# A change to a kernel

A Trainium2 kernel in Tile. Each change is traced through the code before it is run; then its result is given, and at the end why.

## The inputs

The reference program's inputs, by name, type and shape:

~~~text
x: float32 [4, 56, 56, 256]
L0_conv_wq: float32 [256, 256]
L0_conv_bq: float32 [256]
L0_conv_wk: float32 [256, 256]
L0_conv_bk: float32 [256]
L0_conv_wv: float32 [256, 256]
L0_conv_bv: float32 [256]
L0_conv_wo: float32 [256, 256]
L0_conv_bo: float32 [256]
L1_conv_global_feat: float32 [8, 256]
L1_conv_pos: float32 [8, 1024, 3]
L1_conv_W_adj: float32 [256, 256]
L1_conv_W_aff: float32 [256, 256]
L1_conv_b_aff: float32 [256]
L1_conv_ln_gamma: float32 [256]
L1_conv_ln_beta: float32 [256]
L2_conv_w_qkv: float32 [256, 768]
L2_conv_b_qkv: float32 [768]
L2_conv_w_proj: float32 [256, 256]
L2_conv_b_proj: float32 [256]
L2_conv_rpb0: float32 [4, 13, 13]
L2_conv_rpb1: float32 [4, 13, 13]
L3_conv_qkv_weight: float32 [768, 256]
L3_conv_qkv_bias: float32 [768]
L3_conv_proj_weight: float32 [256, 256]
L3_conv_proj_bias: float32 [256]
L3_conv_rel_bias_table: float32 [169, 8]
L3_conv_rel_index: int32 [2401]
~~~

## The kernel

This version passes the check below. Parts that the changes do not touch are left out, as marked.

~~~python
from contextlib import ExitStack
import numpy as np
import concourse.bass as bass
import concourse.tile as tile
from concourse import mybir
from concourse._compat import with_exitstack
from concourse.masks import make_identity
FP = mybir.dt.float32
I32 = mybir.dt.int32
AF = mybir.ActivationFunctionType
ALU = mybir.AluOpType
AX = mybir.AxisListType
PSUM = bass.MemoryType.PSUM
NIMG = 4
S = 56
T = S * S
C = 256
P = 128
CC = C // P
HD = 32
NH = 8
SCALE = HD ** -0.5
NCH = 7
CH = T // NCH
QT = 112
NT = T // QT
PAD = S + 6
KP = 2 * PAD
G2 = S // 2
WN = 49
WC = 8 * WN
# ... lines 32 to 38 left out
TR = 7
NB0 = S // TR
BT = TR * S
COLS = (0, 16, 28, 40, 56)
NTC = 4
# ... lines 44 to 51 left out
def row_runs(k0, nk, n):
    at = 0
    while at < nk:
        r, c = divmod(k0 + at, n)
        rows = (nk - at) // n if c == 0 else 1
        cols = n if c == 0 and rows else min(n - c, nk - at)
        rows = max(rows, 1)
# ... lines 59 to 68 left out
    out, at = {}, 0
# ... lines 70 to 78 left out
    out, at = {}, 0
# ... lines 80 to 85 left out
def _constants():
# ... lines 87 to 99 left out
    for (a, b), (y0, (x0, x1), (r0, nr), (c0, n), nk, second, at) in types.items():
# ... lines 101 to 110 left out
    rows = np.array([[1, 1], [0, 1], [1, 0]], f)
# ... lines 112 to 141 left out
def fused_blocks(ctx: ExitStack, tc: tile.TileContext, d: dict):
# ... lines 143 to 197 left out
    with tc.tile_pool(name="setup", bufs=1) as sp:
# ... lines 199 to 226 left out
        NR = 169
# ... lines 228 to 235 left out
        hot = sp.tile([P, 2, WN, 98], FP, name="hot")
# ... lines 237 to 253 left out
        for ty in range(4):
# ... lines 255 to 291 left out
    def attend(pool, width, head, units, po, sums):
        q, k, mask, v = units
# ... lines 294 to 307 left out
            at = pool.tile([KP, 4 * QT], FP, tag="at", name="at", bufs=3)
# ... lines 309 to 331 left out
    def out_project(w, bias, attn, g):
        for m in range(CC):
            pm = project(w, m * P, lambda h: attn[:, h, :], CH)
            xs = xT[:, m, g * CH:(g + 1) * CH]
# ... lines 336 to 338 left out
    def layer0():
        with tc.tile_pool(name="l0", bufs=1) as big, tc.tile_pool(name="l0w", bufs=2) as pool:
# ... lines 341 to 369 left out
            mask = m0.to_broadcast([QT, 2, 8 * PAD])
# ... lines 371 to 393 left out
    def layer1():
        with tc.tile_pool(name="l1", bufs=1) as big, tc.tile_pool(name="l1w", bufs=2) as pool:
# ... lines 396 to 447 left out
                    at = pool.tile([QT, 4 * QT], FP, tag="at", name="at1", bufs=3)
# ... lines 449 to 482 left out
    def layer2():
        with tc.tile_pool(name="l2", bufs=1) as big, tc.tile_pool(name="l2w", bufs=2) as pool:
# ... lines 485 to 489 left out
            def by_class(dst, src, act, first):
                rows = src.shape[1] // (2 * S)
# ... lines 492 to 537 left out
            for g in range(NCH):
# ... lines 539 to 549 left out
                for i in range(4):
# ... lines 551 to 582 left out
                    for head in range(4, 8, 2):
                        attend(pool, 8 * S, head, (
# ... lines 585 to 587 left out
                            [(u * QT, n, lambda h, slot=slot, n=n: v2[:n, a, b, slot, (h - 4) * HD:(h - 3) * HD])
                             for u, (slot, n) in enumerate(vt2)],
# ... lines 590 to 598 left out
    def layer3(store_rows):
        with tc.tile_pool(name="l3", bufs=1) as big, tc.tile_pool(name="l3w", bufs=2) as pool:
            gst = group_stats(big)
            for wr in range(8):
                rows = [(0, 7, 7 * wr + 3)] if wr < 7 else [(0, 4, S - 4), (4, 3, 0)]
                def pieces(win, h):
                    for i0, n, r0 in rows:
                        img = xT[:, h, r0 * S:(r0 + n) * S].rearrange("p (r c) -> p r c", c=S)
                        yield (win[:, 0:7, i0:i0 + n, :].rearrange("p w i j -> p i w j"),
                               img[:, :, 3:52].rearrange("p r (w j) -> p r w j", j=7))
                        yield win[:, 7, i0:i0 + n, 0:4], img[:, :, 52:56]
                        yield win[:, 7, i0:i0 + n, 4:7], img[:, :, 0:3]
# ... lines 611 to 633 left out
                sums = pool.tile([98, 4, NH], FP, tag="sums", name="sums3")
                ty = 2 * (wr == 7)
                for head in range(0, NH, 2):
# ... lines 637 to 646 left out
                    nc.vector.tensor_tensor(
                        lg[:, :, 0:3, :], sv[:, :, 0:3, :],
                        mk[:, ty].rearrange("p j (o k) -> p j o k", o=1).to_broadcast([98, 2, 3, 98]), ALU.add)
                    nc.vector.tensor_tensor(lg[:, :, 3, :], sv[:, :, 3, :], mk[:, ty + 1], ALU.add)
# ... lines 651 to 660 left out
                        at = pool.tile([98, WC], FP, tag="at", name="at3", bufs=3)
# ... lines 662 to 676 left out
                for _, n, r0 in rows:
                    store_rows(r0, n)
    for b in range(NIMG):
        def store_rows(r0, n):
            nc.sync.dma_start(out=out[b].rearrange("(h p) t -> p h t", p=P)[:, :, r0 * S:(r0 + n) * S],
                              in_=xT[:, :, r0 * S:(r0 + n) * S])
            if b + 1 < NIMG:
                load_rows(b + 1, r0, n)
        layer0()
# ... lines 686 to 689 left out
def direct_blocks(ctx: ExitStack, tc: tile.TileContext, d: dict, watch):
# ... lines 691 to 695 left out
    stream_of = [[d["x"][b] for b in range(NIMG)]]
    stream_of += [[dram.tile([C, T], FP, name=f"x{l}_{b}") for b in range(NIMG)] for l in range(1, 4)]
    stream_of += [[d["out"][b] for b in range(NIMG)]]
# ... lines 699 to 719 left out
        return ps.tile(shape, FP, tag=tag, name="ps_" + tag, bufs=bufs)
# ... lines 721 to 727 left out
    parts_of = [NCH, NB0, NCH, 2 * NSB]
    raw = [[const.tile([P, CC, n, 6], FP, name=f"st{l}_{b}") for b in range(NIMG)] for l, n in enumerate(parts_of)]
    stats, pending = {}, []
    seen_parts = {}
    def add_stats(l, b, i, x):
        if l < 4:
            for h in range(CC):
                nc.vector.bn_stats(out=raw[l][b][:, h, i, :], in_=x[:, h, :])
            seen_parts[l, b] = seen_parts.get((l, b), 0) + 1
# ... lines 737 to 762 left out
    def step_stats():
        if pending:
            pending.pop(0)()
    def known(l, b):
        while (l, b) not in stats:
            pending.pop(0)()
# ... lines 769 to 784 left out
    def value_tiles(v, a, c, n, xn, w, bias, dst):
# ... lines 786 to 788 left out
        mine = sizes[2 * a:2 * a + 2]
        for j, k in enumerate(mine):
# ... lines 791 to 794 left out
        for k in sorted(set(mine)):
            js = [j for j, kj in enumerate(mine) if kj == k]
# ... lines 797 to 808 left out
    def attend_quads(pool, units):
        def logits(w):
# ... lines 811 to 813 left out
            for u, (k, q, *_) in enumerate(w["pieces"]):
# ... lines 815 to 819 left out
            nc.scalar.activation(ev[1], s[1][:nk, :, :nu * nq], AF.Exp, accum_out=w.get("sum"))
            nc.vector.tensor_tensor(ev[0], s[0][:nk, :, :nu * nq], w["mask"].to_broadcast([nk, 2, nu * nq]), ALU.add)
            nc.scalar.activation(ev[0], ev[0], AF.Exp)
            nc.gpsimd.tensor_tensor(ev[1], ev[1], w["emask"].to_broadcast([nk, 2, nu * nq]), ALU.mult)
        def products(w):
            nk, nq = w["nk"], w["nq"]
            for k in range(2):
                for u, (_, _, v, start, stop) in enumerate(w["pieces"]):
# ... lines 828 to 832 left out
        held, done = None, no_step
        for w in units:
            logits(w)
            done()
            w["fill"]()
            if held:
                products(held)
                done = held["done"]
            held = w
        done()
        products(held)
        held["done"]()
    def attend_pairs(pool, units):
        def logits(w):
# ... lines 847 to 850 left out
            for i, (k, q, _) in enumerate(w["quads"]):
# ... lines 852 to 855 left out
            for a in range(2):
# ... lines 857 to 859 left out
                if a == 0:
                    nc.vector.tensor_tensor(parts(ev), parts(sv), w["mask"], ALU.add)
# ... lines 862 to 865 left out
                w["e"].append(e)
# ... lines 867 to 873 left out
        def products(w):
            nk, nq = w["nk"], w["nq"]
            for k in range(2):
                for i, (_, _, v) in enumerate(w["quads"]):
# ... lines 878 to 883 left out
                                start=(u == 0), stop=(u == 1 - k))
        held = None
        for w in units:
            logits(w)
            if held:
                both(held)
            w["fill"]()
            if held:
                products(held)
                held["done"]()
            held = w
# ... lines 895 to 906 stand in the diff
    hr = lambda j: slice(j * HD, (j + 1) * HD)
    def layer0(early, big, pool, brief):
        types, width = tile_types()
        xs, looks = {}, {}
        def load(r, held=xs, tag="x"):
            b, g = divmod(r, NCH)
            held[r] = brief.tile([P, CC, CH], FP, tag=tag, name="x0", bufs=3 if tag == "x" else 4)
            nc.sync.dma_start(out=held[r], in_=tokens_of(0, b, g * CH, CH))
        def first_look(r):
            add_stats(0, *divmod(r, NCH), looks.pop(r))
        q = {(0, i): brief.tile([P, CC, BT], FP, tag="q", name="q0", bufs=6) for i in range(3)}
        for r in (3, 4, 5, 6, 0, 1, 2):
            load(r, *(() if r < 3 else (looks, "xs")))
            if r < 3:
                add_stats(0, 0, r, xs[r])
            else:
                first_look(r)
# ... lines 924 to 934 left out
        vd = [dram.tile([T, C], FP, name=f"vd0_{b}") for b in range(NIMG)]
        xns, attns, ahead = {}, {}, []
        def prepare(r):
            c = r % NCH
            xn = xns[r] = brief.tile([P, CC, CH + P // 2], FP, tag="xn", name="xn0")
            x = xs.pop(r)
            at = left(c, CH)
            for h in range(CC):
                normalise(xn[:, h, at:at + CH], x[:, h, :], known(0, r // NCH), h)
            if at:
                end = left(c - 1, CH) + CH
                nc.scalar.copy(xn[:, :, :at], ahead[0][:, :, end - at:end])
            ahead[:] = [xn]
            if 3 < r + 2 < NIMG * NCH:
                load(r + 2)
        def project_rows(r):
            b, g = divmod(r, NCH)
            xn = xns.pop(r)
            at = left(g, CH)
            v = brief.tile([P, 4, C], FP, tag="v", name="v0", bufs=1)
            def values(a):
                value_tiles(v, a, g, CH, xn, wv, bv0, vd[b])
            def keys(m):
                pm = project(wk, m * P, lambda h: xn[:, h, at:at + CH], CH)
                rows = pm.rearrange("p (r c) -> p r c", c=S)
                for i in range(NTC):
                    c0, n = key_range(*COLS[i:i + 2])
                    dst = (kE if i in (0, NTC - 1) else kI)[:, m, i // 2, 8 * g:8 * (g + 1), :]
                    nc.scalar.activation(dst, rows[:, :, c0:c0 + n], AF.Identity, bias=bk0[:, m:m + 1])
            def queries(m):
                pm = project(wq, m * P, lambda h: xn[:, h, at:at + CH], CH)
                y = 8 * g
                while y < 8 * (g + 1):
                    i, y1 = y // TR, min((y // TR + 1) * TR, 8 * (g + 1))
                    if (b, i) not in q:
                        q[b, i] = brief.tile([P, CC, BT], FP, tag="q", name="q0", bufs=6)
                    nc.scalar.activation(q[b, i][:, m, (y - TR * i) * S:(y1 - TR * i) * S],
# ... lines 972 to 978 stand in the diff
            (r0, _), (x0, x1) = key_range(TR * g, TR * (g + 1)), COLS[t:t + 2]
            _, _, (_, nr), _, nk, second, at = types[ty]
            c0, n = key_range(x0, x1)
            nq = TR * (x1 - x0)
            kk = (kE if t in (0, NTC - 1) else kI)[:, :, t // 2].rearrange("p q r c -> p q (r c)")
            qq = q[b, g].rearrange("p q (r c) -> p q r c", c=S)[:, :, :, x0:x1]
            box = {}
            def gather():
                box["o"] = psum_tile("o", 2)
                box["v"] = pool.tile([P, 2, C], FP, tag="vp", name="vp0", bufs=3)
                src = vd[b][:, :]
                for u, k0 in enumerate((0, second)):
                    for p, y, x, rows, cols in row_runs(k0, nk, n):
                        nc.sync.dma_start(out=box["v"][p:p + rows * cols, u, :], in_=bass.AP(
                            src.tensor, src.offset + ((r0 + y) * S + c0 + x) * C, [[S * C, rows], [C, cols], [1, C]]))
            def finish():
                pv = box["o"][:, :4 * nq].rearrange("p (q k c) -> p q k c", q=CC, c=nq)
                rs = pool.tile([P, CC * QT], FP, tag="rs", name="rs0")[:, :CC * nq]
                rv = rs.rearrange("p (q c) -> p q c", q=CC)
                if ty == (1, 1):
                    nc.vector.reciprocal(rv, pv[:, :, 1, :])
                else:
                    nc.vector.tensor_tensor(
                        rv, pv[:, :, 1, :],
                        outside[:, 3 * ty[0] + ty[1]:3 * ty[0] + ty[1] + 1, :nq].to_broadcast([P, CC, nq]), ALU.add)
                    nc.vector.reciprocal(rv, rv)
                seen_by_row(pool, rs, NTC * r + t)
                nc.vector.tensor_tensor(
                    attns[r].rearrange("p q (r c) -> p q r c", c=S)[:, :, :, x0:x1],
                    pv[:, :, 0, :].rearrange("p q (r c) -> p q r c", c=x1 - x0),
                    rs.rearrange("p (q r c) -> p q r c", q=CC, c=x1 - x0), ALU.mult)
            def quad(hq):
                def keys(j, u):
                    k0 = r0 * n + u * second
                    return kk[hr(j), hq, k0:k0 + nk]
                return (keys, lambda j: qq[hr(j), hq],
                        lambda j, u: box["v"][:nk, u, (4 * hq + j) * HD:(4 * hq + j + 1) * HD])
            m = [m0t[:nk, a:a + 1, at:at + 2 * nq].rearrange("p (o i) c -> p o i c", o=1).to_broadcast([nk, 2, 2, 2 * nq])
                 for a in range(2)]
            return dict(quads=[quad(0), quad(1)], nk=nk, nq=nq, mask=m[0], emask=m[1], first=gather, done=finish,
                        o=lambda k, i: box["o"][:, (2 * i + k) * nq:(2 * i + k + 1) * nq])
        def project_out(r):
            b, g = divmod(r, NB0)
            x = pool.tile([P, CC, BT], FP, tag="xr", name="xr0")
            nc.sync.dma_start(out=x, in_=tokens_of(0, b, g * BT, BT))
            def step(m):
                pm = project(wo, m * P, lambda h: attns[r][:, h, :], BT)
                nc.vector.scalar_tensor_tensor(x[:, m, :], pm, bo0[:, m:m + 1], x[:, m, :], ALU.add, ALU.add)
                if m:
                    add_stats(1, b, g, x)
# ... lines 1029 to 1068 stand in the diff
        table = table_steps(*both)
        attend_pairs(pool, stream())
        for step in project_out(NIMG * NB0 - 1):
            step()
    def layer1(early, big, pool, late, next_layer):
        NB, REST = divmod(T, P)
        NC4 = NB // 4
        nonlocal m_bufs
        m_bufs = 1
        w_aff = weight(early, "waff", C)
        acc = big.tile([P, NB, C + 1], FP, name="acc")
# ... lines 1080 to 1086 left out
        def tokens(b, c, ps_a=ps_m):
# ... lines 1088 to 1091 left out
            def load():
                x = box["x0"] = early.tile([P, CC, 512], FP, tag="x", name="x1")
                if c < NC4:
                    nc.sync.dma_start(out=x[:, :, :n], in_=tokens_of(1, b, 4 * c * P, n))
                else:
                    for i in range(2):
                        nc.sync.dma_start(out=x[:, :, i * REST:(i + 1) * REST], in_=tokens_of(1, b, NB * P, REST))
                box["x"] = early.tile([P, CC, 512], FP, tag="xn", name="xn1")
# ... lines 1100 to 1103 left out
            def lengths():
# ... lines 1105 to 1107 left out
                for i, t in enumerate(tiles):
# ... lines 1109 to 1116 left out
            def values(i0):
# ... lines 1118 to 1134 left out
            return [load], [lambda h=h: normal(h) for h in range(CC)], [lambda: values(0), lengths] + [lambda i=i: values(i) for i in range(2, m, 2)] + [unit_length]
# ... lines 1136 to 1141 left out
        def logits(b, j, first, last):
            n = (last - first) * P
            s = psum_tile("s", 2)
            for h in range(CC):
                nc.tensor.matmul(s[:, :n], lhsT=xd[j][:, h, :], rhs=xnT[:, h, first * P:last * P],
# ... lines 1147 to 1155 left out
        def settle(tile):
            while open_tiles and open_tiles[0] <= tile:
                add = next((a for a in small if a[2] == -1), None)
# ... lines 1159 to 1161 left out
                else:
                    due.pop(0)[1]()
        def tick():
            nonlocal ticked
            ticked += 1
            if due and due[0][0] <= ticked:
                due.pop(0)[1]()
            elif ticks:
                ticks.pop(0)()
# ... lines 1171 to 1176 left out
        def rest_logits(q):
# ... lines 1178 to 1190 left out
            own = pool.tile([REST, REST], FP, tag="own", name="own", bufs=1)
            nc.scalar.activation(own, s[:REST, :REST], AF.Exp, scale=5.0)
            nc.gpsimd.tensor_tensor(own, own, offd[:REST, :REST], ALU.mult)
            return e, own
        def rest_transposed(e):
            at = pool.tile([P, 512], FP, tag="at", name="at1")
# ... lines 1197 to 1201 left out
        def rest_products(b, q, e, own, at):
            po = psum_tile("o", 2)
            for i in range(4):
# ... lines 1205 to 1210 left out
                for a in range(2):
                    nc.tensor.matmul(po[a * REST:(a + 1) * REST, :C + 1], lhsT=at[:, i * P + a * REST:i * P + (a + 1) * REST],
                                     rhs=xw[:, 8 * q + 4 * a + i, :], start=(i == 0), stop=(i == 3 and (a == 1 or own is None)))
                tick()
            if own is not None:
                nc.tensor.matmul(po[:REST, :C + 1], lhsT=own, rhs=xw[:REST, NB, :], start=False, stop=True)
# ... lines 1217 to 1220 left out
        def transposed(b, j, first, last, e):
            at = pool.tile([P, 512], FP, tag="at", name="at1")
            others = [i for i in range(first, last) if i != j]
            if others:
# ... lines 1225 to 1228 left out
                sl = slice((others[0] - first) * P, (last - first) * P)
                nc.scalar.copy(at[:, sl], pt[:, sl])
            return at
        def products(b, j, first, last, e, at):
            col = lambda i: slice((i - first) * P, (i - first + 1) * P)
            others = [i for i in range(first, last) if i != j]
# ... lines 1235 to 1243 left out
            rows = list(range(first, last))
            if first == j:
                by_row(rows.pop(0))
            for n, i in enumerate(others):
                by_column(i)
                if n:
                    by_row(rows.pop(0))
                tick()
            for i in rows:
                by_row(i)
        full = {}
        def residual(b, c):
            if (b, c) not in xr and c < NCH:
                if NCH * b + c >= 3:
                    b3, c3 = divmod(NCH * b + c - 3, NCH)
# ... lines 1259 to 1261 left out
            return xr.get((b, c))
        def finish(b, j):
            n = P if j < NB else REST
            if j < NB:
                if len(open_tiles) > 4:
                    settle(open_tiles[-5])
                open_tiles.append((b, j))
# ... lines 1269 to 1291 left out
            def leaky():
                nc.vector.scalar_tensor_tensor(y, y, 0.01, y, ALU.mult, ALU.max)
                if j < NB:
                    small.append((done + 3, add, -1))
            def add():
# ... lines 1297 to 1301 left out
                while t0 < j * P + n:
# ... lines 1303 to 1307 left out
                    full[b, c] = full.get((b, c), 0) + t1 - t0
# ... lines 1309 to 1319 left out
        units = []
        for b in range(NIMG):
            if b == 0:
                units += [(b, None, q) for q in range(2)]
            for j in range(NB):
                units += [(b, j, i, min(i + 4, NB)) for i in range(j, NB, 4)]
                if j == 0:
                    units.append((b, None, 2))
                if b + 1 < NIMG and 0 <= j - 20 < 2:
                    units.append((b + 1, None, j - 20))
        turn = iter(range(6 * (NC4 + 1)))
        fresh = [tokens(0, c, lambda: psum_tile(*(("v", 2), ("o", 2), ("t", 1), ("s", 2))[next(turn) % 4])) for c in range(NC4 + 1)]
        for c in range(2):
            fresh[c][0].pop()()
        for step in fresh[0][1]:
            step()
        for c in range(NC4 + 1):
            for step in (fresh[c + 1][1] if c < NC4 else []) + fresh[c][2]:
                step()
            if c + 2 <= NC4:
                fresh[c + 2][0].pop()()
        small, done = [], 0
        normals = {}
        def ready(chunk):
            for step in normals.pop(chunk, []):
# ... lines 1345 to 1347 left out
        def small_step():
            for i, (when, step, chunk) in enumerate(small):
                if when <= done:
                    small.pop(i)
# ... lines 1352 to 1354 left out
            step_stats()
# ... lines 1356 to 1360 left out
        def replace(b, c):
            if b < NIMG:
                for item in [a[2] for a in small if a[2] not in (None, -1)]:
                    now(item)
                (load,), normals[b, c], steps = tokens(b, c)
                load()
                ticks.extend([no_step] * 4 + normals[b, c])
                small[:0] = [(done + 12, step, (b, c)) for step in steps]
# ... lines 1369 to 1376 left out
        e = begin(units[0])
        for k, w in enumerate(units):
            b, j, first = w[:3]
            if first == j:
# ... lines 1381 to 1384 left out
                if (b, j) == (NIMG - 2, 8):
# ... lines 1386 to 1388 left out
            if k + 2 < len(units) and units[k + 2][1] == units[k + 2][2]:
                scaled(units[k + 2][1])
            ahead = begin(units[k + 1]) if k + 1 < len(units) else None
# ... lines 1392 to 1407 left out
    def layer2_ahead(early, held):
        xs = held["xs"] = {}
        def load(i):
            b, c = divmod(i, 2 * NSB)
            xs[i] = early.tile([P, CC, WC2], FP, tag="x", name="x2")
            nc.sync.dma_start(out=xs[i], in_=tokens_of(2, b, c * WC2, WC2))
        held["load"] = load
        load(0)
        held["w"] = weight(early, "wqkv2", 3 * C)
        bias = held["bias"] = early.tile([P, 4, w1 + w2], FP, name="bias2", bufs=1)
# ... lines 1418 to 1423 left out
    def layer2(held, big, pool, brief, last_steps):
        nonlocal m_bufs
        m_bufs = 2
        xs, load, w_qkv, bias = (held[n] for n in ("xs", "load", "w", "bias"))
# ... lines 1428 to 1434 left out
        vd = [dram.tile([T, C], FP, name=f"vd2_{b}") for b in range(NIMG)]
        def prepare(i):
            b, c = divmod(i, 2 * NSB)
            x = xs.pop(i)
            if i + 1 < NIMG * 2 * NSB:
                load(i + 1)
            xn = xns[i] = brief.tile([P, CC, 448], FP, tag="xn", name="xn2")
            at = left(c, WC2)
            for h in range(CC):
                normalise(xn[:, h, at:at + WC2], x[:, h, :], known(2, b), h)
            if at:
                end = left(c - 1, WC2) + WC2
                nc.scalar.copy(xn[:, :, :at], ahead[0][:, :, end - at:end])
            ahead[:] = [xn]
        def project_rows(i):
            b, c = divmod(i, 2 * NSB)
            xn = xns.pop(i)
            at = left(c, WC2)
            v = brief.tile([P, 4, C], FP, tag="v", name="v2", bufs=1)
            if c % 2 == 0 and i // 2 not in q:
                q[i // 2] = brief.tile([P, CC, 2 * WC2], FP, tag="q", name="q2", bufs=3)
            qc = q[i // 2][:, :, c % 2 * WC2:(c % 2 + 1) * WC2]
            def values(a):
                value_tiles(v, a, c, WC2, xn, w_qkv[:, :, 2 * C:], bv2, vd[b])
            def keys(m):
                pm = project(w_qkv, C + m * P, lambda h: xn[:, h, at:at + WC2], WC2)
                rows = pm.rearrange("p (r c) -> p r c", c=S)
                act = lambda o, i: nc.scalar.activation(o, i, AF.Identity, bias=bk2[:, m:m + 1])
                if m == 0:
                    for t in range(NTC):
                        c0, n = window_range(*COLS[t:t + 2], S)
                        dst = (kE if t in (0, NTC - 1) else kI)[:, t // 2]
                        act(dst[:, TR * c:TR * (c + 1), :], rows[:, :, c0:c0 + n])
                else:
                    for a in range(2):
                        r = (a - TR * c) % 2
                        i0 = (TR * c + r) // 2
                        i1 = i0 + (TR - r + 1) // 2
                        for t in range(2):
                            src = rows[:, r::2, 22 * t:22 * t + 34].rearrange("p i (j b) -> p b i j", b=2)
                            act(k2[:, a, t, :, i0:i1, :], src)
            def queries(m):
                pm = project(w_qkv, m * P, lambda h: xn[:, h, at:at + WC2], WC2)
                nc.scalar.activation(qc[:, m, :], pm, AF.Identity, bias=qbias[:, 1, m:m + 1], scale=SCALE)
            return [lambda f=f, m=m: f(m) for f in (values, keys, queries) for m in range(2)]
        def pair(r, m, i):
            im, g = divmod(r, NSB)
# ... lines 1482 to 1490 left out
            else:
                n, y, at0 = G2, g, w1
                a, b = divmod(i, 2)
# ... lines 1494 to 1496 left out
            _, ways, (_, nr), nc_, nk, second, at = (types2 if m else types1)[tile_type(y, n // TR), 0 if m else i % 2]
            at += at0
            r0 = window_range(TR * y, TR * y + TR, n)[0]
            nw = cols[0][1] - cols[0][0]
            nq = TR * nw
            qq = view(q[r])
            def gather():
# ... lines 1504 to 1506 left out
                for t in range(2):
# ... lines 1508 to 1512 left out
                    for u, k0 in enumerate((0, second)):
                        for p, ky, kx, rows, some in row_runs(k0, nk, nc_):
                            nc.sync.dma_start(out=box["v"][p:p + rows * some, t, u, :], in_=bass.AP(
                                src.tensor, src.offset + v0 + ky * sr + kx * sc, [[sr, rows], [sc, some], [1, P]]))
            def finish():
# ... lines 1518 to 1520 left out
                seen_by_row(pool, rs, NIMG * NB0 * NTC + 8 * r + 4 * m + i)
# ... lines 1522 to 1527 left out
                else:
                    for t, (x0, x1) in enumerate(cols):
                        nc.vector.tensor_tensor(dst[:, :, x0:x1], pv[:, t, 0, :].rearrange("p (r c) -> p r c", c=nw),
                                                rs[:, t * nq:(t + 1) * nq].rearrange("p (r c) -> p r c", c=nw), ALU.mult)
            def quad(t):
                def keys(j, u):
                    k0 = r0 * nc_ + u * second
                    return kk[t][hr(j), k0:k0 + nk]
                return keys, lambda j: qq[hr(j), :, cols[t][0]:cols[t][1]], lambda j, u: box["v"][:nk, t, u, hr(j)]
# ... lines 1537 to 1539 left out
            return dict(quads=[quad(0), quad(1)], nk=nk, nq=nq, mask=both(0), emask=both(2), first=gather, done=finish,
                        o=lambda k, t: box["o"][:, (2 * t + k) * nq:(2 * t + k + 1) * nq])
        def project_out(r):
            b, g = divmod(r, NSB)
            def step(y, m, box={}):
                c = 2 * g + y
                if m == 0:
                    box["x"] = pool.tile([P, CC, WC2], FP, tag="xr", name="xr2")
                    nc.sync.dma_start(out=box["x"], in_=tokens_of(2, b, c * WC2, WC2))
                x = box["x"]
                pm = project(w_p, m * P, lambda h: attns[r][:, h, y * WC2:(y + 1) * WC2], WC2)
                nc.vector.scalar_tensor_tensor(x[:, m, :], pm, bp2[:, m:m + 1], x[:, m, :], ALU.add, ALU.add)
                if m:
                    add_stats(3, b, c, x)
                    nc.sync.dma_start(out=tokens_of(3, b, c * WC2, WC2), in_=x)
            return [lambda m=m, y=y: step(y, m) for y in range(2) for m in range(CC)]
        def stream():
            n = NIMG * NSB
            for r in range(n):
                attns[r] = pool.tile([P, CC, 2 * WC2], FP, tag="attn", name="attn2")
                work = [[] for _ in range(8)]
                for y, i in enumerate((2 * r + 3, 2 * r + 4)):
                    if i < 2 * n:
                        v0, v1, k0, k1, q0, q1 = lazily(project_rows, i, 6)
                        for a, steps in enumerate(((v0, k0), (v1, q0), (k1,), (q1,))):
                            work[4 * y + a] += steps
                    if i + 1 < 2 * n:
                        work[4 * y + 3].append(lambda i=i: prepare(i + 1))
                if r:
                    for u, step in zip((2, 3, 6, 7), project_out(r - 1)):
                        work[u].append(step)
                for u in (1, 4, 5):
                    work[u].append(step_stats)
                for u, w in enumerate(pair(r, m, i) for i in range(4) for m in range(2)):
                    w["fill"] = lambda steps=work[u]: [f() for f in steps]
                    yield w
        prepare(0)
        for i in range(3):
            prepare(i + 1)
            for step in project_rows(i):
                step()
                if i and last_steps:
                    last_steps.pop(0)()
        for step in last_steps:
            step()
        attend_pairs(pool, stream())
        for step in project_out(NIMG * NSB - 1):
            step()
    m3d = dram.tile([98, 2, NH, 4, 98], FP, name="m3d")
    def table_steps(big, pool):
        NR, NQ = 169, 7
        idx = big.tile([P, WN, WN], I32, name="idx")
        nc.sync.dma_start(out=idx.rearrange("p a b -> p (a b)"), in_=d["relidx"].to_broadcast([P, WN * WN]))
        row = big.tile([P, 2], I32, name="row")
        nc.gpsimd.iota(row, pattern=[[P, 2]], base=0, channel_multiplier=1)
        rowf = big.tile([P, 2], FP, name="rowf")
        nc.vector.tensor_copy(rowf, row)
        tab = big.tile([P, 2, NH], FP, name="tab")
        nc.sync.dma_start(out=tab[:, 0], in_=d["table"][:P])
        nc.sync.dma_start(out=tab[:NR - P, 1], in_=d["table"][P:])
# ... lines 1600 to 1605 stand in the diff
            hot = pool.tile([P, 2, NQ * WN], FP, tag="hot", name="hot")
# ... lines 1607 to 1618 stand in the diff
            nc.vector.tensor_copy(base[:, :, q0:q0 + NQ], pt[:98, :NQ * NH].rearrange("p (q h) -> p h q", h=NH))
        def mask(ty):
            m = pool.tile([98, NH, 98], FP, tag="m3", name="m3")
            for w in range(2):
                sl = slice(w * WN, (w + 1) * WN)
                nc.vector.tensor_tensor(m[:, :, sl], base, t3[:, ty:ty + 1, sl].to_broadcast([98, NH, WN]), ALU.add)
            mv = m.rearrange("p (q j) k -> p q j k", j=4)[:, :, 2:4]
# ... lines 1626 to 1632 stand in the diff
        nc.vector.tensor_tensor(pos, pos, pos, ALU.mult)
        nc.vector.tensor_scalar(pos, pos, POS_MAX ** 2, 2 * SUM_MAX, ALU.is_gt, ALU.mult)
        nc.vector.tensor_reduce(watch[1][:, 2 * CC:2 * CC + 1], pos, AX.X, ALU.add)
        nc.vector.tensor_tensor(pos[:, :CC], adj, adj, ALU.mult)
        nc.vector.tensor_scalar(pos[:, :CC], pos[:, :CC], ADJ_MAX ** 2, 2 * SUM_MAX, ALU.is_gt, ALU.mult)
        nc.vector.tensor_reduce(watch[1][:, 2 * CC + 1:], pos[:, :CC], AX.X, ALU.add)
    def layer3(early, big, pool, brief):
        def image_rows(wr):
            return [(0, 7, 7 * wr + 3)] if wr < 7 else [(0, 4, S - 4), (4, 3, 0)]
        def transfer(l, r, x, out):
            b, wr = divmod(r, 8)
# ... lines 1644 to 1646 left out
        xs, xns, vs, qk, attns, ahead = {}, {}, {}, {}, {}, []
        vd = [dram.tile([T, C], FP, name=f"vd3_{b}") for b in range(NIMG)]
        def load(r):
            xs[r] = early.tile([P, CC, WC], FP, tag="x", name="x3")
            transfer(3, r, xs[r], 0)
        load(0)
        w_qkv = weight(early, "wqkv3", 3 * C)
        m3 = big.tile([98, 2, NH, 4 * 98], FP, name="m3l")
        nc.sync.dma_start(out=m3, in_=m3d.rearrange("p a h w k -> p a h (w k)"))
        w_p = weight(pool, "wp3", C)
        def parts(win, x):
            win = win.rearrange("p (w i j) -> p w i j", i=7, j=7)
            img = x.rearrange("p (r c) -> p r c", c=S)
            yield (win[:, 0:7].rearrange("p w i j -> p i w j"), img[:, :, 3:52].rearrange("p r (w j) -> p r w j", j=7))
            yield win[:, 7, :, 0:4], img[:, :, 52:56]
            yield win[:, 7, :, 4:7], img[:, :, 0:3]
        def prepare(r):
            x = xs.pop(r)
            if r + 1 < NIMG * 8:
                load(r + 1)
            c = r % 8
            xn = xns[r] = early.tile([P, CC, 448], FP, tag="xn", name="xn3", bufs=3)
            at = left(c, WC)
            for h in range(CC):
                for w, xv in parts(xn[:, h, at:at + WC], x[:, h, :]):
                    normalise(w, xv, known(3, r // 8), h)
            if at:
                end = left(c - 1, WC) + WC
                nc.scalar.copy(xn[:, :, :at], ahead[0][:, :, end - at:end])
            ahead[:] = [xn]
        def project_rows(r):
            at = left(r % 8, WC)
            xn = xns.pop(r)[:, :, at:at + WC]
            qT = pool.tile([P, CC, WC], FP, tag="q", name="q3")
            kT = pool.tile([P, CC, WC], FP, tag="k", name="k3")
            qk[r] = qT, kT
            def keys(m):
                pm = project(w_qkv, C + m * P, lambda h: xn[:, h, :], WC)
                nc.scalar.activation(kT[:, m, :], pm, AF.Identity, bias=bk3[:, m:m + 1])
            def queries(m):
                pm = project(w_qkv, m * P, lambda h: xn[:, h, :], WC)
                nc.scalar.activation(qT[:, m, :], pm, AF.Identity, bias=qbias[:, 2, m:m + 1], scale=SCALE)
            return [lambda f=f, m=m: f(m) for m in range(2) for f in (keys, queries)]
        def gather(r):
            b, c = divmod(r, 8)
            vs[r] = pool.tile([98, 4, C], FP, tag="v", name="v3")
            nc.sync.dma_start(out=vs[r], in_=vd[b][c * WC:(c + 1) * WC, :].rearrange("(k p) c -> p k c", p=98))
        def values(r):
            b, c = divmod(r, 8)
            xn = xns[r]
            v = pool.tile([P, 4, C], FP, tag="vt", name="vt3", bufs=1)
            def step(a):
                value_tiles(v, a, c, WC, xn, w_qkv[:, :, 2 * C:], bv3, vd[b])
                if a == 0 and r:
                    gather(r - 1)
                if a and r == NIMG * 8 - 1:
                    gather(r)
            return [lambda a=a: step(a) for a in range(2)]
        def quad(r, hq):
            b, wr = divmod(r, 8)
# ... lines 1707 to 1723 left out
            i = 2 * (NIMG * 8 + r) + hq
            return dict(pieces=[piece(u) for u in range(4)], nk=98, nq=98, width=WC, mask=mk[:, 0:2, :],
                        emask=mk[:, 2:4, :], sum=watch[2][:98, i:i + 1], o=output, first=no_step, done=finish)
        def project_out(r):
            x = pool.tile([P, CC, WC], FP, tag="xr", name="xr3")
            transfer(3, r, x, 0)
            def step(m):
                pm = project(w_p, m * P, lambda h: attns[r][:, h, :], WC)
                pr = pool.tile([P, WC], FP, tag="pr", name="pr3")
                nc.scalar.activation(pr, pm, AF.Identity, bias=bp3[:, m:m + 1])
                for w, xv in parts(pr, x[:, m, :]):
                    nc.gpsimd.tensor_tensor(xv, xv, w, ALU.add)
                if m:
                    transfer(4, r, x, 1)
            return [lambda m=m: step(m) for m in range(CC)]
        def stream():
            n = NIMG * 8
            for r in range(n):
                attns[r] = pool.tile([P, CC, WC], FP, tag="attn", name="attn3", bufs=3)
                rows = lazily(project_rows, r + 1, 4) if r + 1 < n else []
                ahead_values = lazily(values, r + 2, 2) if r + 2 < n else []
                out = project_out(r - 2) if r > 1 else []
                for hq in range(CC):
                    steps = out[hq:hq + 1] + rows[2 * hq:2 * hq + 2] + ahead_values[hq:hq + 1]
                    if hq and r + 3 < n:
                        steps.append(lambda r=r: prepare(r + 3))
                    steps.append(step_stats)
                    w = quad(r, hq)
                    w["fill"] = lambda steps=steps: [f() for f in steps]
                    yield w
        prepare(0)
        prepare(1)
        for r in range(2):
            for step in values(r):
                step()
        for step in project_rows(0):
            step()
        prepare(2)
        attend_quads(pool, stream())
        for r in range(NIMG * 8 - 2, NIMG * 8):
            for step in project_out(r):
                step()
    E = mybir.EngineType
    def run(l, layer, fixed, kinds):
        nonlocal ps
        with ExitStack() as pools:
            own = [pools.enter_context(pool_of(l, k)) for k in kinds]
            ps = pools.enter_context(tc.tile_pool(name=f"dpsum{l}", bufs=2, space=PSUM, reuse_waits="tile"))
            if fixed:
                pools.enter_context(tc.manual_schedule(engines=fixed))
            return layer(own)
# ... lines 1775 to 1781 stand in the diff
        last_steps = run(1, lambda own: layer1(*own, late, lambda: layer2_ahead(early, held)), {E.PE, E.DVE}, range(3))
        run(2, lambda own: layer2(held, *own, last_steps), None, range(1, 4))
    run(3, lambda own: layer3(*own), {E.PE, E.DVE, E.Activation, E.Pool}, range(4))
def unsafe(tc, pool, watch, flag):
    nc = tc.nc
    n = len(watch)
    t = pool.tile([P, n + 2], FP, name="bounds")
    for i, w in enumerate(watch):
        nc.vector.tensor_reduce(t[:, i:i + 1], w, AX.X, ALU.add)
    nc.vector.tensor_tensor(t[:, :n], t[:, :n], t[:, :n], ALU.mult)
# ... lines 1792 to 1798 left out
def _bias2(rpb, n):
    types, width = window_types(n)
    m = np.full((P, 4, width), NEG, np.float32)
    for y1, tiles, (r0, _), nc_, nk, second, at in types.values():
        for x1, x2 in tiles:
            qr, qc = np.divmod(np.arange(TR * (x2 - x1)), x2 - x1)
            y, x, c0 = y1 + qr, x1 + qc, window_range(x1, x2, n)[0]
            y0, x0 = np.clip(y - 3, 0, n - 7), np.clip(x - 3, 0, n - 7)
            for u, k0 in enumerate((0, second)):
                kr, kc = np.divmod(k0 + np.arange(nk), nc_)
# ... lines 1809 to 1815 left out
def _arrays(i):
# ... lines 1817 to 1819 left out
    g["x"] = f(np.asarray(i["x"]).reshape(NIMG, T, C).transpose(0, 2, 1))
# ... lines 1821 to 1838 left out
    g["table"] = f(i["L3_conv_rel_bias_table"])
    g["relidx"] = f(np.asarray(i["L3_conv_rel_index"]).reshape(1, WN * WN))
    g.update(_constants())
    return g
def _build(arrays):
# ... lines 1844 to 1847 left out
    d["out"] = nc.dram_tensor("out_x", (NIMG, C, T), FP, kind="ExternalOutput").ap()
    with tile.TileContext(nc) as tc:
        with tc.tile_pool(name="flag", bufs=1) as pool:
            flag = pool.tile([1, 1], I32, name="flag")
            with tc.tile_pool(name="watch", bufs=1) as wp:
                watch = [wp.tile([P, n], FP, name=f"watch{n}") for n in (WC, 2 * CC + 2, 4 * NIMG * 8, 2 * NIMG * NB0 * NTC)]
# ... lines 1854 to 1861 left out
def kernel(**inputs):
    from concourse.bass_utils import run_bass_kernel_spmd
# ... lines 1864 to 1867 left out
    return np.ascontiguousarray(y.transpose(0, 2, 1)).reshape(NIMG, S, S, C)
~~~

## The check

Each version is built for the chip and then run in the instruction-level simulator with its race detector on. The run must end, and the outputs must be finite and agree with the reference within bounds. A version can fail by a data race, a semaphore race, a deadlock, NaN or inf, wrong values, a read of memory that it has not written, or a refusal by the build. The simulator fills memory that was never written with NaN and refuses most reads of bytes that still belong to an earlier tile. Tile gives a tile its slot at its first write; tiles of one tag take their slots in the order in which the code first writes them, while other ready work may be reordered; a deadlock over slots is found when the kernel is built.

## Change 1, to the kernel above

~~~diff
--- before.py
+++ after.py
@@ -895,12 +895,6 @@
         both(held)
         products(held)
         held["done"]()
-    def spread(units, steps):
-        n = len(units)
-        for i, w in enumerate(units):
-            mine = steps[i * len(steps) // n:(i + 1) * len(steps) // n]
-            w["fill"] = lambda mine=mine: [f() for f in mine]
-            yield w
     def lazily(make, i, n):
         made = []
         return [lambda k=k: (made or made.extend(make(i)), made[k]()) for k in range(n)]
@@ -972,7 +966,7 @@
                                          pm[:, (y - 8 * g) * S:(y1 - 8 * g) * S],
                                          AF.Identity, bias=qbias[:, 0, m:m + 1], scale=SCALE)
                     y = y1
-            return [lambda f=f, m=m: f(m) for f in (values, keys, queries) for m in range(2)]
+            return [lambda f=f, m=m: f(m) for f, m in ((values, 0), (keys, 0), (values, 1), (queries, 0), (keys, 1), (queries, 1))]
         def pair(r, t):
             b, g = divmod(r, NB0)
             ty = (tile_type(g, NB0), tile_type(t, NTC))
@@ -1029,40 +1023,52 @@
                     nc.sync.dma_start(out=tokens_of(1, b, g * BT, BT), in_=x)
             return [lambda m=m: step(m) for m in range(CC)]
         def stream():
-            n = NIMG * NCH
+            n, nb = NIMG * NCH, NIMG * NB0
             rows = []
-            for c in range(2, n):
-                rows += lazily(project_rows, c, 6)
-                rows.append(lambda c=c: prepare(c + 1) if c + 1 < n else None)
+            for c in range(3, n):
+                steps = lazily(project_rows, c, 6)
+                steps.insert(2, lambda c=c: prepare(c + 1) if c + 1 < n else None)
+                rows += steps
             look_at = {}
             for b in range(NIMG - 1):
                 for i in range(NCH):
                     look_at.setdefault(NB0 * b + min(i // 2 + (b == 0), 3), []).append((b + 1) * NCH + i)
+            def needed(r):
+                b, g = divmod(min(r + 1, nb - 1), NB0)
+                last = min(TR * (g + 1) + 3, S)
+                c = next(c for c in range(NCH) if c == NCH - 1 or (c + 1) * CH // P * P >= last * S)
+                return max(min(len(rows), len(rows) * (r + 1) // (nb - 1)), 7 * (b * NCH + c - 3) + 6)
             gone = 0
-            for r in range(NIMG * NB0):
+            for r in range(nb):
                 b, g = divmod(r, NB0)
-                to = min(len(rows), (7 * (7 * r + 12)) // 8)
-                steps, gone = rows[gone:to], to
-                steps += [lambda i=i: first_look(i) for i in sorted(looks)]
-                steps.append(lambda r=r: [load(i, looks, "xs") for i in look_at.get(r + 1, [])])
-                for i in range(3 if g > 3 or g == 0 else 0):
-                    steps.insert(2 * i, step_stats)
+                to = needed(r)
+                work = [rows[gone + (to - gone) * u // NTC:gone + (to - gone) * (u + 1) // NTC] for u in range(NTC)]
+                gone = to
+                for u, i in enumerate(sorted(looks)):
+                    work[u].append(lambda i=i: first_look(i))
+                work[3].append(lambda r=r: [load(i, looks, "xs") for i in look_at.get(r + 1, [])])
+                for u in (0, 2, 3) if g > 3 or g == 0 else ():
+                    work[u].insert(0, step_stats)
                 if r:
-                    steps += table[:3]
-                    if len(table) in (1, 2, 3):
-                        steps.append(tables.close)
-                    del table[:3]
-                    at = (len(steps) + 1) // 2
-                    steps[at:at] = project_out(r - 1)
+                    for u in range(3):
+                        if table:
+                            work[u].append(table.pop(0))
+                            if not table:
+                                work[u].append(tables.close)
+                    for u, step in zip((2, 3), project_out(r - 1)):
+                        work[u].append(step)
                 attns[r] = pool.tile([P, CC, BT], FP, tag="attn", name="attn0")
-                yield from spread([pair(r, t) for t in range(NTC)], steps)
+                for u in range(NTC):
+                    w = pair(r, u)
+                    w["fill"] = lambda steps=work[u]: [f() for f in steps]
+                    yield w
         for r in range(3):
             prepare(r)
             if r == 0:
                 load(3)
-            if r < 2:
-                for step in project_rows(r):
-                    step()
+            for step in project_rows(r):
+                step()
+        prepare(3)
         check_sizes(pool)
         tables = ExitStack()
         both = [tables.enter_context(tc.tile_pool(name=f"t{n}", bufs=n, side="right", reuse_waits="tile")) for n in (1, 2)]
@@ -1600,6 +1606,7 @@
         t3 = big.tile([98, 4, 98], FP, name="t3")
         nc.sync.dma_start(out=t3, in_=d["c_m3"])
         base = big.tile([98, NH, WN], FP, name="base")
+        held = {}
         def look_up(q0):
             idxf = pool.tile([P, NQ, WN], FP, tag="idxf", name="idxf")
             nc.vector.tensor_copy(idxf, idx[:, q0:q0 + NQ, :])
@@ -1607,12 +1614,17 @@
             for a, n in ((0, P), (1, NR - P)):
                 nc.vector.tensor_scalar(hot[:n, a, :], idxf[:n].rearrange("p q k -> p (q k)"),
                                         rowf[:n, a:a + 1], None, ALU.is_equal)
+            held[q0] = hot
+        def rows_of(q0):
+            hot = held[q0]
             pb = ps_m()
             for a, n in ((0, P), (1, NR - P)):
                 nc.tensor.matmul(pb[:NH, :NQ * WN], lhsT=tab[:n, a, :], rhs=hot[:n, a, :], start=(a == 0), stop=(a == 1))
-            tb = pool.tile([NH, NQ, 98], FP, tag="tb", name="tb")
+            tb = held[q0] = pool.tile([NH, NQ, 98], FP, tag="tb", name="tb")
             for w in range(2):
                 nc.vector.tensor_copy(tb[:, :, w * WN:(w + 1) * WN], pb[:NH, :NQ * WN].rearrange("p (q k) -> p q k", k=WN))
+        def turn(q0):
+            tb = held.pop(q0)
             pt = ps_m()
             for q in range(NQ):
                 nc.tensor.transpose(pt[:98, q * NH:(q + 1) * NH], tb[:, q, :], ident[:NH, :NH])
@@ -1626,7 +1638,7 @@
             nc.scalar.activation(mv, mv, AF.Exp)
             for pair in [3] if ty % 2 else range(3):
                 nc.sync.dma_start(out=m3d[:, ty // 2, :, pair, :], in_=m)
-        return [lambda q=q: look_up(q) for q in range(0, WN, NQ)] + [lambda ty=ty: mask(ty) for ty in range(4)]
+        return [lambda f=f, q=q: f(q) for q in range(0, WN, NQ) for f in (look_up, rows_of, turn)] + [lambda ty=ty: mask(ty) for ty in range(4)]
     def check_sizes(pool):
         pos = pool.tile([P, d["pos"].shape[1]], FP, name="pos")
         nc.sync.dma_start(out=pos, in_=d["pos"])
@@ -1775,7 +1787,7 @@
     def pool_of(l, k):
         return tc.tile_pool(name=f"d{l}" + ("e", "", "w", "l")[k], bufs=(2, 1, 2, 2)[k],
                             side="right" if l % 2 else "left", reuse_waits="tile")
-    run(0, lambda own: layer0(*own), None, range(4))
+    run(0, lambda own: layer0(*own), {E.PE, E.DVE}, range(4))
     with pool_of(2, 0) as early, ExitStack() as ends:
         late = ends.enter_context(pool_of(1, 3))
         held = {}
~~~

### Trace

1. The diff by hunk.
   - `spread` is removed; its only printed use was in the `layer0` stream.
   - `project_rows` returns values 0, keys 0, values 1, queries 0, keys 1, queries 1 (PSUM from `ps_m`; tiles `v`, `q`, `kE`, `kI`).
   - `stream` gets `rows` starting at chunk 3, `prepare(c + 1)` at position 2 of each chunk, a quota `needed(r)`, and per-unit `work` lists.
   - The prologue projects chunks 0 to 2 and prepares chunk 3 (tags `xn`, `x`).
   - `look_up` is split into `look_up`, `rows_of`, `turn` (tags `hot`, `tb`, PSUM from `ps_m`).
   - `run(0, ...)` now fixes the order on PE and DVE.

2. `spread`. The stream now sets `w["fill"]` itself, for all four units of each block. No other printed line calls the name.

3. Slots in the prologue. Does `prepare(3)` ask for an `xn` slot that is never freed? The pool has 2 buffers, so `xn3` takes the slot of `xn1`. Its reader is `project_rows(1)`, earlier in code. Tag `x` has 3: `load(5)` in `prepare(3)` takes the slot of `x2`, last read by `prepare(2)`. In the stream, `prepare(4)` follows values 0 and keys 0 of chunk 3; `xn4` needs `xn2`, whose readers, `project_rows(2)` and the copy in `prepare(3)`, are earlier. The same pattern repeats with each chunk. No cycle under a fixed PE and DVE order.

4. Statistics. `prepare(7)` needs all seven looks of image 1. It sits at row index 7*3+2 = 23. `look_at` gives loads at blocks 0, 1, 2 and looks at blocks 1, 2, 3. The quota after block 3 is 22, so index 23 runs in block 4, after the looks. `prepare(14)` is index 72, in block 12, with looks done by block 11; `prepare(21)` is index 121, in block 21, with looks done by block 19. These close by position.

5. Table steps. There are 7*3+4 = 25, three a block from block 1. One block takes look_up, rows_of and turn of the same `q0`; `held[q0]` is set before `rows_of` reads it, then replaced by `tb` and popped in `turn`. `tables.close` is appended behind the last step. Each is written before it is read.

6. Keys overwritten by the next image. Block 5 reaches quota 33, which includes keys of chunk 7, rows 0 to 7 of `kE`/`kI`. Blocks 6 and 7 of the old image read rows from 39 upward. By block 7 (quota 45) chunk 9's first keys, rows 16 to 23, are issued. No live row is replaced early in code order.

7. What the quota guarantees. `len(rows)` is 25*7 = 175, `nb` is 32, so `needed(r)` is the larger of 175*(r+1)//31 (capped at 175) and `7 * (b * NCH + c - 3) + 6`, taken for block r+1. Chunk k occupies indices 7(k-3) to 7(k-3)+6: values 0, keys 0, prepare, values 1, queries 0, keys 1, queries 1. The second term therefore covers six items, through keys 1, and leaves out queries 1 of that chunk. Is queries 1 needed by block r+1?

8. Query rows. Block g reads rows 7g to 7g+6; chunk c carries rows 8c to 8c+7.
   - g=1: `last` 17, 952 tokens, c=2 (1280 of whole 128-token tiles). Rows to 13 lie in chunk 1. Not needed.
   - g=2: 1344 tokens, c=3; rows to 20 lie in chunk 2. Not needed.
   - g=3: 1736 tokens, c=3 (1792); rows 24 to 27 lie in chunk 3. Needed.
   - g=4: c=4, rows to 34 reach chunk 4. g=5: 2520 tokens, c=5 (2688), rows 40 and 41 lie in chunk 5. g=6: c=6, row 48 is in chunk 6.
   So from g=3 on, the last item matters, and only the proportional term can supply it.

9. Image 0. Blocks 3, 4, 5, 6 need 7, 14, 21, 28 items before they start; quotas after blocks 2, 3, 4, 5 are 16, 22, 28, 33. Enough. Image 1: block 13 (g=5) needs 70, quota after 12 is 73; block 14 needs 77, quota 79. Enough.

10. Image 2. Block 19 (g=3) needs 105, quota after 18 is 107. Block 20 (g=4) needs 112, and 175*20//31 = 112. Exactly enough. Block 21 (g=5) uses chunk 14+5 = 19, indices 112 to 118, so it needs 119. After block 20 the quota is max(175*21//31 = 118, 7*16+6 = 118) = 118. Index 118, queries 1 of chunk 19, is left out.

11. Can block 21 still receive it in time? `attend_pairs` does `logits(w)` before `w["fill"]()`. Index 118 is the first item of block 21's own lists, so it runs in a fill after the logits of block 21, unit 0 at the earliest. Those logits come from `quads=[quad(0), quad(1)]` with `qq[hr(j), hq]`, and `quad(1)` takes `q[2, 5][:, 1]`, all seven rows. Rows 35 to 39 came from chunk 18; rows 40 and 41 of half 1 are written only by `queries(1)` of chunk 19. The tile exists (chunk 18's queries made it), so no KeyError intervenes.

12. Does scheduling rescue it? Dependencies follow code order: the later ACT write becomes a write after the PE read and must wait for it. PE order is now fixed as well. The matmul therefore reads 2*56 query columns of half 1 that this tile has not received, restricted to x 0 to 15 for unit 0. Tag `q` has 6 slots in rotation, so those bytes last belonged to an earlier block's `q`. It recurs: block 22 needs 126 with quota 125, and block 27 needs 154 with quota 153.

13. Weighing. Steps 3 to 6 leave no deadlock or race on the printed lines; the wait of the late write on the early read closes no cycle. The short quota is certain on every schedule, because code order itself places the read first. The forecast is a refused read in image 2, block 21, unit 0: query bytes of the tile not yet written and still holding an earlier tile's data.

Verdict before the run: it reads memory that it has not written, or goes out of bounds (chance of passing: 4 in 100).

### Result

The version read memory that it had not written, or went out of bounds.

~~~text
RuntimeError: Attempt to read data for sbuf tensor q0_6493 (id: 785) accessed memory that's potentially conflicting with
  - q0_4594 (line 964, id: 564)
~~~

## Trying a fix

Steps 10 and 11 found it: q0_6493 is then likely block 21's query tile; q0_4594, made at line 964, the slot's earlier tenant. The quota must include queries 1 before logits. Changing + 6 to + 7 in `needed` also mends blocks 22 and 27 to 30, unlike reordering items.

~~~diff
--- before.py
+++ after.py
@@ -1038,5 +1038,5 @@
                 last = min(TR * (g + 1) + 3, S)
                 c = next(c for c in range(NCH) if c == NCH - 1 or (c + 1) * CH // P * P >= last * S)
-                return max(min(len(rows), len(rows) * (r + 1) // (nb - 1)), 7 * (b * NCH + c - 3) + 6)
+                return max(min(len(rows), len(rows) * (r + 1) // (nb - 1)), 7 * (b * NCH + c - 3) + 7)
             gone = 0
             for r in range(nb):
~~~

The quotas before blocks 21, 22 and 27 to 30 become 119, 126, 154, 161, 168 and 175, so both query halves precede the logits. The largest is len(rows), 175, and no quota falls. At most one item moves a block earlier, always a queries 1 whose tile queries 0 already made, so slots and key rows keep their order. A second fault under the fixed PE and DVE order remains possible. Chance of passing: 88 in 100.

The patched version passed the check.

The pass confirms the cause and that nothing else fails in the simulator; the patched version was not run on a chip. The patch cures the fault and keeps the whole change. It also raises quotas that were not short, such as the one before block 16, from 90 to 91. The forecast leaves out that the split of `rows` among a block's four units shifts too. Its "At most one item moves a block earlier" holds for one quota, not for the whole run: several quotas rise by one, and index 153, queries 1 of chunk 24, moves two blocks, from block 27 to block 25. Its "unlike reordering items" is false: with `prepare(c + 1)` placed last in each chunk, `+ 6` would already cover queries 1 (not run). No other printed place needs mending.

## Why change 1 failed

The rule comes from the code's order: the bytes of a tile that a matmul reads must be written before that read in code order. The larger of the two terms in `needed` has to reach the end of a chunk, where queries 1 stands, wherever the next block reads that chunk's queries.

Before the change, `(7 * (7 * r + 12)) // 8` was 133 after block 20, against 125 needed there. A chip would be harmed (not run): the matmul would take stale queries, since the late write follows the read.

The trace in hindsight. Steps 10 and 11 decided it, and the message bears out the forecast of a refused read of `q` bytes. The list of short blocks in step 12 is incomplete: blocks 28, 29 and 30 are short by one too.

Step 6 is loose in "quota 33, which includes keys of chunk 7": the quota covers indices 28 to 32 of that chunk, which hold only `keys(0)`; `keys(1)` is index 33. Step 11 is false in "the first item of block 21's own lists": `step_stats` is inserted ahead of it, so it is second, still after the logits.

Step 11 also rests on the left-out lines of `logits`. The patched version's pass settles for the simulator that steps 3 to 6 hide no second failure.

To carry over. When a quota on deferred steps is rewritten, count up to the last step that the next block needs of the last chunk it reads, and evaluate both terms of the maximum for each block, since the proportional term can hide a floor one item short for the first images.
